# A change to a kernel

A Trainium2 kernel in raw Bass. Each change is traced through the code before it is run; then its result is given, and at the end why.

## The inputs

From the reference program:

~~~python
kernel_name = 'mk_xattn_ffn_d1_seqx_r8_8edb69'
~~~

The reference program's inputs, by name, type and shape:

~~~text
x: float32 [4, 256, 128]
ctx_1024: float32 [4, 512, 128]
L0_xattn_cos: float32 [512, 32]
L0_xattn_sin: float32 [512, 32]
L0_xattn_ln_lat_g: float32 [128]
L0_xattn_ln_lat_b: float32 [128]
L0_xattn_ln_ctx_g: float32 [128]
L0_xattn_ln_ctx_b: float32 [128]
L0_xattn_Wq: float32 [128, 1024]
L0_xattn_Wkv: float32 [128, 2048]
L0_xattn_Wo: float32 [1024, 128]
L0_xattn_bo: float32 [128]
L0_ffn_router_w: float32 [8, 128]
L0_ffn_w1: float32 [8, 256, 128]
L0_ffn_b1: float32 [8, 256]
L0_ffn_w2: float32 [8, 128, 256]
L0_ffn_b2: float32 [8, 128]
~~~

## The kernel

This version passes the check below. Parts that the changes do not touch are left out, as marked.

~~~python
from contextlib import ExitStack
import numpy as np
import concourse.bass as bass
from concourse import mybir
F32 = mybir.dt.float32
F32R = mybir.dt.float32r
U32 = mybir.dt.uint32
ALU = mybir.AluOpType
ACT = mybir.ActivationFunctionType
P = 128
B = 4
NQ = 256
NK = 512
D = 128
HEADS = 16
DH = 64
INNER = HEADS * DH
G = 4
GH = HEADS // G
PAIRS = HEADS // 2
KT = NK // P
QT = NQ // P
TOK = B * NQ
TT = TOK // P
E = 8
FF = 256
FT = E * FF // P
CH = 512
# ... lines 29 to 34 left out
WK_HI, WK_LO, WQ_HI, WQ_LO, WV_HI, WV_LO = (INNER * n for n in range(6))
W1_HI, W1_LO, W2_HI, W2_LO = (E * FF * n for n in range(4))
# ... lines 37 to 42 left out
def constants():
# ... lines 44 to 54 left out
    c[:, C_IOTA:] = np.tile(np.arange(E, dtype=np.float32), TT)
    return c
class Chain:
    def __init__(self, eng, sem, per_round):
        self.eng, self.sem, self.per, self.n, self.base = eng, sem, per_round, 0, 0
    def start(self, round_):
        self.base, self.n = round_ * self.per, 0
    def put(self, ins):
        self.n += 1
        ins.then_inc(self.sem, 1)
    def wait(self):
        self.eng.wait_ge(self.sem, self.base + self.n)
    def link(self, ins):
        self.put(ins)
        self.wait()
    def end(self):
        assert self.n == self.per, (self.n, self.per)
# ... lines 72 to 83 stand in the diff
X_AT, SLOTS = KT, B * KT + TT
def x_slot(t):
    return X_AT + t
# ... lines 87 to 93 stand in the diff
    q_scratch = nc.dram_tensor("q_scratch", [G, GH, DH, NQ], F32, kind="Internal").ap()
    with stack:
        def sb(name, shape, dt=F32):
            return stack.enter_context(nc.sbuf_tensor(name, shape, dt))
        def sem(name):
            return stack.enter_context(nc.semaphore(name))
        def flat(ap):
            return ap.rearrange("p a b -> p (a b)")
        w_split = sb("w_split", [P, 3 * E * FF], F32R)
        wo_sb = sb("wo_sb", [P, PAIRS, D])
        k_stack = sb("k_stack", [P, HEADS, NK], F32R)
        q_dup = sb("q_dup", [P, HEADS, NQ], F32R)
        q_lo = sb("q_lo", [P, PAIRS, NQ], F32R)
        v_sb = sb("v_sb", [P, KT, INNER])
        e_raw = sb("e_raw", [P, 2, KT * NQ])
        e_clip = sb("e_clip", [P, 4, KT * NQ])
        o_scaled = sb("o_scaled", [P, PAIRS, NQ])
        half_sum = sb("half_sum", [P, 2 * NQ])
        key_sum = sb("key_sum", [P, 8, NQ])
# ... lines 113 to 116 left out
        q_hi = sb("q_hi", [P, 2, NQ], F32R)
# ... lines 118 to 124 left out
        recip = sb("recip", [P, NQ])
        recip_hi = sb("recip_hi", [P, NQ], F32R)
# ... lines 127 to 137 left out
        sel_head = sb("sel_head", [P, PAIRS, P], F32R)
# ... lines 139 to 155 left out
        head_raw = flat(o_sb[:, 0:4, :])
        c_rows = cT_all[:].rearrange("p a (t d) -> p (a t) d", d=D)
        x_rows = xT_all[:].rearrange("p a (t d) -> p (a t) d", d=D)
        w1_raw = flat(cT_all[:])
        w2_raw = (flat(rope_c[:]), flat(rope_s[:]))
        exp_raw = flat(k_lo[:])[0:2 * E, :].bitcast(F32)
        h_norm = flat(k_hi[:]).bitcast(F32).rearrange("p (t d) -> p t d", d=D)
        hT = flat(xT_all[:])
        hT_hi = flat(q_dup[:, 0:4, :])
        hT_lo = flat(q_dup[:, 4:8, :])
        combT = flat(k_stack[0:2 * E, 0:2, :])
        sel_exp = flat(k_stack[0:2 * E, 2:4, :])
        b2_hi = q_dup[0:2 * E, 8, 0:D]
        b2_lo = q_dup[0:2 * E, 8, D:2 * D]
        mid_hi = k_stack[:, 4:4 + BUF, :]
        mid_lo = flat(q_lo[:]).rearrange("p (b n) -> p b n", n=CH)
        w2_lo = flat(k_stack[:, 8:12, :])
# ... lines 173 to 175 left out
        y_out = e_raw[:, 1, 0:CH].rearrange("p (t d) -> p t d", d=D)
        ps = [stack.enter_context(nc.psum_tensor(f"ps{n}", [P, 2, 512], F32)) for n in range(4)]
        def bank(n):
            return ps[n // 2][:, n % 2, :]
# ... lines 180 to 186 stand in the diff
        in_x0 = sem("in_x0")
        in_first = sem("in_first")
        in_qkv = [sem(f"in_qkv{n}") for n in range(3)]
        in_rope = sem("in_rope")
        in_more = sem("in_more")
        in_rest = sem("in_rest")
        in_up = sem("in_up")
        in_down = sem("in_down")
        in_exp = sem("in_exp")
        w_hi_done = sem("w_hi_done")
# ... lines 197 to 202 stand in the diff
        var_done = sem("var_done")
# ... lines 204 to 211 stand in the diff
        affine0x = sem("affine0x")
        affine = sem("affine")
        c_hi_done = sem("c_hi_done")
        split_done = sem("split_done")
# ... lines 216 to 220 left out
        k_stored = sem("k_stored")
        k_loaded = [sem(f"k_loaded{g}") for g in range(G)]
        q_filled = sem("q_filled")
        q_hi_done = sem("q_hi_done")
        q_lo_done = sem("q_lo_done")
        q_stored = sem("q_stored")
        q_loaded = [sem(f"q_loaded{g}") for g in range(G)]
        v_filled = sem("v_filled")
        v_done = sem("v_done")
# ... lines 230 to 264 left out
        mid_hi_done = sem("mid_hi_done")
        mid_lo_done = sem("mid_lo_done")
        down_done = sem("down_done")
# ... lines 268 to 273 left out
        def _(sp):
            sp.dma_start(c_rows[:, 0:KT, :], ctx_in[0].rearrange("(t p) d -> p t d", p=P)).then_inc(in_ctx0, 16)
            sp.dma_start(x_all[:, 0:QT, :], x[0].rearrange("(t p) d -> p t d", p=P)).then_inc(in_x0, 16)
            sp.dma_start(ident[:], consts[:, C_ID:C_ID + P]).then_inc(in_first, 16)
            sp.dma_start(vec_sb[:], vecs).then_inc(in_first, 16)
            sp.dma_start(w_raw[:, 0, :], wk).then_inc(in_qkv[0], 16)
            sp.dma_start(w_raw[:, 1, :], wq).then_inc(in_qkv[1], 16)
            sp.dma_start(cos_sb[:], cos_t).then_inc(in_rope, 16)
            sp.dma_start(sin_sb[:], sin_t).then_inc(in_rope, 16)
            sp.dma_start(w_raw[:, 2, :], wv).then_inc(in_qkv[2], 16)
            sp.dma_start(c_rows[:, KT:, :], ctx_in[1:].rearrange("b (t p) d -> p (b t) d", p=P)).then_inc(in_more, 16)
            sp.dma_start(x_all[:, QT:, :], x[1:].rearrange("b (t p) d -> p (b t) d", p=P)).then_inc(in_more, 16)
            rest = [
                (head_raw, consts[:, C_HEAD:C_HEAD + PAIRS * P]),
# ... lines 288 to 290 left out
                (iota[:].rearrange("p t e -> p (t e)"), consts[:, C_IOTA:C_IOTA + TT * E]),
                (b1_sb[:], b1_t), (router_sb[:], router_t), (b2_sb[0:E, :], b2), (b2_sb[E:2 * E, :], b2),
            ]
            for dst, src in rest:
                sp.dma_start(dst, src).then_inc(in_rest, 16)
            assert len(rest) == REST
            def move_group(n, g, keys_first=False):
                def store_queries():
                    sp.wait_ge(q_hi_done, n + 1)
                    sp.dma_start(q_scratch[g].rearrange("(a h) d q -> (h d) a q", a=2),
# ... lines 301 to 303 left out
                for part, hi, ready in ((k_hi, True, k_hi_done), (k_lo, False, k_lo_done)):
                    sp.wait_ge(ready, n + 1)
                    for odd in range(2):
                        at = 0 if hi != bool(odd) else DH
                        dst = k_scratch[g].rearrange("(jj jo) r s -> jo jj r s", jo=2)[odd, :, at:at + DH, :]
                        sp.dma_start(dst.rearrange("jj (r x) s -> jj r (x s)", x=2),
                                     flat(part[DH * odd:DH * odd + DH, :, :]).bitcast(F32)).then_inc(k_stored, 16)
# ... lines 311 to 323 stand in the diff
                for s in range(G):
                    move_group(b * G + AHEAD + s, (AHEAD + s) % G)
            sp.wait_ge(split_done, B)
            sp.wait_ge(c_hi_done, B)
            sp.dma_start(w1_raw, w1_t).then_inc(in_up, 16)
            move_group(B * G - 1, G - 1)
            for n in range(2):
                sp.dma_start(w2_raw[n], w2_t[:, n * 2 * NK:(n + 1) * 2 * NK]).then_inc(in_down, 16)
            sp.dma_start(exp_raw, consts[0:2 * E, C_EXP:C_EXP + E * P]).then_inc(in_exp, 16)
            for c in range(CHUNKS):
                sp.wait_ge(final_done, c + 1)
                sp.dma_start(out[c * CH // NQ:(c + 1) * CH // NQ].rearrange("b (t p) d -> p (b t) d", p=P),
                             y_out).then_inc(stored, 16)
            sp.wait_ge(stored, 16 * CHUNKS)
        @block.tensor
        def _(pe):
            mm = nc.tensor.matmul
            def three(dst, w, w_lo, m, m_lo, start=True, stop=True):
                mm(dst, w, m, start=start, stop=False)
                mm(dst, w_lo, m, start=False, stop=False)
                return mm(dst, w, m_lo, start=False, stop=stop)
            def turn(dst, rows):
                for t, row in enumerate(rows):
                    ins = nc.tensor.transpose(dst[:, t * P:(t + 1) * P], row, ident[:])
                return ins
# ... lines 349 to 357 left out
            def queries(n, g, to=QUERY_B):
                for pair in range(2):
                    at = (2 * g + pair) * P
                    ins = three(bank(to)[:, pair * NQ:(pair + 1) * NQ], w_split[:, WQ_HI + at:WQ_HI + at + P],
                                w_split[:, WQ_LO + at:WQ_LO + at + P], xT_hi[:], xT_lo[:])
                ins.then_inc(q_filled, 1)
            def values(n, g, half, to=None):
                to = VALUE_B[half] if to is None else to
# ... lines 366 to 375 left out
            def scores(b, h):
                g, odd = h // GH, h % 2
                if h % GH == 0:
                    pe.wait_ge(k_loaded[g], b * 16 + 16)
                    pe.wait_ge(q_loaded[g], b * 32 + 32)
                    pe.wait_ge(q_lo_done, b * G + g + 1)
                after(pe, exp_done, b * HEADS + h - 1)
                hi_rows = slice(DH * odd, DH * odd + DH)
                for kt in range(KT):
                    dst = ps[h % 2][:, kt // 2, (kt % 2) * NQ:(kt % 2) * NQ + NQ]
# ... lines 386 to 389 left out
            def weigh(b, pair):
                if pair % 2 == 0:
                    pe.wait_ge(v_done, b * 2 * G + pair + 2)
# ... lines 393 to 400 left out
            def sums(b, g):
                pe.wait_ge(in_rest, REST * 16)
                pe.wait_ge(ksum_done, b * HEADS + (g + 1) * GH)
                if g == 0:
                    after(pe, resid_done, b)
                for j in range(GH):
                    ins = mm(bank(5)[32 * j:32 * j + 32, 0:NQ], sel_sum[:, g, :], key_sum[:, (g * GH + j) % 8, :],
                             start=(g == 0), stop=(g == G - 1))
                ins.then_inc(sums_done, 1)
            def spread(b, k, banks):
                if k == 0:
                    pe.wait_ge(sel_done, 1)
# ... lines 413 to 416 left out
                for pair in (2 * k, 2 * k + 1):
                    dst = bank(banks[k])[:, (pair % 2) * NQ:(pair % 2) * NQ + NQ]
                    mm(dst, sel_head[:, pair, :], recip_hi[:], start=True, stop=False)
                    ins = mm(dst, sel_head[:, pair, :], recip_lo[:], start=False, stop=True)
                ins.then_inc(spread_done, 1)
            def project(b, scaled=o_scaled):
                pe.wait_ge(scaled_done, b * 4 + 4)
                for t in range(QT):
                    for pair in range(PAIRS):
                        ins = mm(bank(OUT_B)[:, t * D:(t + 1) * D], scaled[:, pair, t * P:(t + 1) * P],
# ... lines 427 to 441 stand in the diff
                if part == 0:
                    pe.wait_ge(hn_done, r + 1)
                    for i, t in enumerate(tiles):
                        ins = turn(bank(ROUTE_B[r])[:, i * P:], [h_norm[:, t, :]])
                    ins.then_inc(hT_filled, 1)
                if part == 1:
                    pe.wait_ge(hT_done, r + 1)
                    for i, t in enumerate(tiles):
                        ins = mm(bank(ROUTE_B[r])[:, i * E:(i + 1) * E], hT[:, t * P:(t + 1) * P], router_sb[:],
                                 start=True, stop=True)
                    ins.then_inc(logits_done, 1)
                if part == 2:
                    pe.wait_ge(comb_done, r + 1)
                    for i, t in enumerate(tiles):
                        ins = turn(bank(ROUTE_B[r])[0:2 * E, i * P:], [comb[:, t, :]])
                    ins.then_inc(combT_filled, 1)
            def batch(b, first=False, last=False):
                for p in range(PAIRS):
                    s, even = p // 2, p % 2 == 0
# ... lines 461 to 468 stand in the diff
                    scores(b, 2 * p)
# ... lines 470 to 486 stand in the diff
                        weigh(b - 1, PAIRS - 1)
                        sums(b - 1, G - 1)
                    if fill and not even:
                        pe.wait_ge(k_taken, n + 1)
                        values(n, g, 0)
                    if p == 2 and not first:
                        spread(b - 1, 1, SPREAD_B)
                    if p >= 1:
# ... lines 495 to 504 stand in the diff
                        pe.wait_ge(k_taken, n + 1)
                        queries(n, g)
# ... lines 507 to 523 stand in the diff
            pe.wait_ge(w_lo_done, 2)
            queries(0, 0, AHEAD_B[0][1])
            pe.wait_ge(w_lo_done, 3)
            pe.wait_ge(k_taken, 1)
            for n, (pair, q_bank, v_banks) in enumerate(AHEAD_B):
                after(pe, v_done, 2 * n - 1)
                values(n, n, 0, v_banks[0])
                if n == 0:
                    queries(1, 1, AHEAD_B[1][1])
                if n == 1:
                    pe.wait_ge(v_done, 2)
# ... lines 535 to 540 stand in the diff
            batch(B - 1, last=True)
            def spread_weights(m):
                c, e = divmod(m, E)
                after(pe, mid_done, 2 * m - 2)
                if e == 0:
                    pe.wait_ge(combT_done, c + 1)
                if m == 1:
                    pe.wait_ge(pv_taken, B * PAIRS)
                mm(bank(COMB_B[m % 2]), sel_exp[:, e * P:(e + 1) * P], combT[:, c * CH:(c + 1) * CH],
                   start=True, stop=True).then_inc(cb_filled, 1)
            def up(n):
                c, f = divmod(n, FT)
# ... lines 553 to 561 left out
                three(bank(UP_B[n % 2]), w_split[:, W1_HI + f * P:W1_HI + (f + 1) * P],
                      w_split[:, W1_LO + f * P:W1_LO + (f + 1) * P],
                      hT_hi[:, tok], hT_lo[:, tok]).then_inc(up_done, 1)
            def down(n):
                c, f = divmod(n, FT)
                if f == 0:
                    if c:
                        pe.wait_ge(resid_done, B)
# ... lines 570 to 579 stand in the diff
                turn(bank(TURNED_B), [yT[:, t * P:(t + 1) * P] for t in range(4)]).then_inc(yTT_done, 1)
            pe.wait_ge(w12_hi_done, 2)
            pe.wait_ge(w12_lo_done, 2)
            up(0)
            up(1)
            weigh(B - 1, PAIRS - 1)
            pe.wait_ge(b2_done, 1)
            pe.wait_ge(exp_done, B * HEADS - 1)
# ... lines 588 to 590 left out
            pe.wait_ge(exp_done, B * HEADS)
            for n in range(2, CHUNKS * FT + LAG):
                if n < CHUNKS * FT:
# ... lines 594 to 596 left out
                if n == 2:
                    sums(B - 1, G - 1)
                if n == FT + 1:
                    spread_weights(E)
                if n in SPREAD_AT:
                    for k in (0, 1, 2) if n == SPREAD_AT[0] else (3,):
                        spread(B - 1, k, SPREAD_LAST_B)
                if n == PROJECT_AT:
                    project(B - 1, o_scaled_last)
                if n in ROUTE_AT:
                    route(1, ROUTE_AT.index(n))
# ... lines 608 to 611 left out
        def _(act):
            copy = nc.scalar.copy
            def affine_rows(dst, src, gain):
                return nc.scalar.activation(dst, src, ACT.Identity, bias=vec_sb[:, gain + 1:gain + 2],
                                            scale=vec_sb[:, gain:gain + 1])
            def context_hi(nb):
                after(act, v_filled, nb * 2 * G)
                copy(cT_hi[:], cT_all[:, bass.ds(nb, 1), :].rearrange("p a k -> p (a k)")).then_inc(c_hi_done, 1)
            def affine_more(i):
# ... lines 621 to 627 stand in the diff
                after(act, k_stored, n * 64)
                copy(flat(k_hi[:]), flat(rope_c[:])).then_inc(k_hi_done, 1)
            def queries_hi(n, at=QUERY_B):
                act.wait_ge(q_filled, n + 1)
                after(act, q_stored, n * 16)
                copy(flat(q_hi[:]), bank(at)).then_inc(q_hi_done, 1)
            def values_out(n, g, half, at=None):
# ... lines 635 to 637 left out
                copy(v_sb[:, 2 * half:2 * half + 2, g * w:(g + 1) * w],
                     bank(at).rearrange("p (t n) -> p t n", t=2)).then_inc(v_done, 1)
            def exps(b, h):
                act.wait_ge(scores_done, b * HEADS + h + 1)
                after(act, clip_done, b * HEADS + h - 1)
                nc.scalar.activation(e_raw[:, h % 2, :], flat(ps[h % 2][:, :, :]), ACT.Exp,
                                     scale=SCALE).then_inc(exp_done, 1)
            def take(b, pair):
                act.wait_ge(pv_done, b * PAIRS + pair + 1)
                after(act, scaled_done, (b - 1) * 4 + pair // 2 + 1)
                copy(o_sb[:, pair, :], bank(4)[:, 0:NQ]).then_inc(pv_taken, 1)
            def route(r, part):
                t0, t1 = ROUTES[r]
                cols = slice(t0 * P, t1 * P)
                if part == 1:
                    act.wait_ge(hT_done, r + 1)
                    copy(hT_hi[:, cols], hT[:, cols]).then_inc(hT_hi_done, 1)
                if part == 2:
                    act.wait_ge(combT_filled, r + 1)
                    w = (t1 - t0) * P
                    copy(combT[:, cols], bank(ROUTE_B[r])[0:2 * E, 0:w]).then_inc(combT_done, 1)
            def w12_hi(start, half, raw):
                at = start + half * 2 * NK
                copy(w_split[:, at:at + 2 * NK], raw).then_inc(w12_hi_done, 1)
            def batch(b, first=False, last=False):
                for p in range(PAIRS):
                    s, even = p // 2, p % 2 == 0
# ... lines 665 to 688 stand in the diff
                    if fill and not even:
                        values_out(n, g, 1)
# ... lines 691 to 698 stand in the diff
                    if last and p in (4, 5):
                        act.wait_ge(in_down, 32)
                        w12_hi(W2_HI, p - 4, w2_raw[p - 4])
                    if last and p == 4:
                        route(0, 1)
                    if last and p == 6:
                        route(0, 2)
            def weight_hi(i):
                act.wait_ge(in_qkv[i], 16)
                at = (WK_HI, WQ_HI, WV_HI)[i]
                copy(w_split[:, at:at + INNER], w_raw[:, i, :]).then_inc(w_hi_done, 1)
# ... lines 710 to 713 left out
            affine_rows(cT_all[:, 0, :], bank(0), 2).then_inc(affine0, 1)
# ... lines 715 to 717 left out
            keys_hi(0)
            queries_hi(0, AHEAD_B[0][1])
            for n, (pair, q_bank, v_banks) in enumerate(AHEAD_B):
                values_out(n, n, 0, v_banks[0])
# ... lines 722 to 727 stand in the diff
                batch(b)
            batch(B - 1, last=True)
            def gelu(n):
                f = n % FT
                act.wait_ge(up_done, n + 1)
                after(act, mid_done, n - BUF + 1)
                nc.scalar.activation(act_out[:, n % BUF, :], bank(UP_B[n % 2]), ACT.Gelu,
                                     bias=b1_sb[:, f:f + 1]).then_inc(gelu_done, 1)
            def part(n):
                act.wait_ge(mid_done, n + 1)
                after(act, down_done, n - BUF + 1)
                copy(mid_hi[:, n % BUF, :], mid[n % BUF]).then_inc(mid_hi_done, 1)
            def result(c):
                act.wait_ge(down_done, (c + 1) * FT)
                after(act, yTT_done, c)
                copy(yT, bank(RESULT_B[c])).then_inc(yT_done, 1)
            gelu(0)
            gelu(1)
            take(B - 1, PAIRS - 1)
            part(0)
            for n in range(2, CHUNKS * FT + 1):
                if n < CHUNKS * FT:
# ... lines 750 to 759 left out
        def _(dve):
            v = nc.vector
            pro = Chain(dve, dve_pro, 0)
            attn = Chain(dve, dve_attn, ATTN)
            rt = Chain(dve, dve_route, 0)
            def norm_stats(chain, rows, at, twice=False):
                n = len(rows)
                for t in range(n):
                    chain.put(v.bn_stats(stats[:, at + t, :], rows[t]))
                chain.wait()
                for t in range(n):
                    chain.put(v.bn_aggr(mv[:, at + t, :], stats[:, at + t, :]))
                chain.wait()
                if twice:
                    return v.tensor_scalar(var_eps[:, at:at + n], mv[:, at:at + n, 1], 1 + EPS, EPS * EPS,
                                           ALU.mult, ALU.add)
                return v.tensor_scalar(var_eps[:, at:at + n], mv[:, at:at + n, 1], EPS, None, ALU.add)
            def normalise(dst, src, t):
                return v.tensor_scalar(dst, src, mv[:, t, 0:1], rstd[:, t:t + 1], ALU.subtract, ALU.mult)
# ... lines 779 to 787 left out
            def rotate(n, pair=KEY_B):
                dve.wait_ge(k_filled, n + 1)
                after(dve, k_hi_done, n)
                after(dve, k_lo_done, n)
                both = ps[pair][:, :, :]
                v.tensor_tensor(rope_c[:], both, cos_sb[:].unsqueeze(1).to_broadcast([P, 2, NK]),
                                ALU.mult).then_inc(dve_rope, 1)
                v.tensor_tensor(rope_s[:], both, sin_sb[:].unsqueeze(1).to_broadcast([P, 2, NK]),
                                ALU.mult).then_inc(k_taken, 1)
            def rotate_sum(n):
                dve.wait_ge(dve_rope, 2 * n + 1)
                dve.wait_ge(k_taken, n + 1)
                v.tensor_tensor(rope_c[:, 0, :], rope_c[:, 0, :], rope_s[:, 1, :], ALU.subtract).then_inc(dve_rope, 1)
                v.tensor_tensor(rope_c[:, 1, :], rope_c[:, 1, :], rope_s[:, 0, :], ALU.add).then_inc(rope_done, 1)
# ... lines 802 to 807 left out
            def queries_lo(n, g, at=QUERY_B):
                dve.wait_ge(q_hi_done, n + 1)
                v.tensor_tensor(flat(q_lo[:, 2 * g:2 * g + 2, :]), bank(at), flat(q_hi[:]).bitcast(F32),
                                ALU.subtract).then_inc(q_lo_done, 1)
# ... lines 812 to 817 left out
            def reciprocals(b):
# ... lines 819 to 822 left out
                v.tensor_tensor(recip_lo[:], recip[:], recip_hi[:].bitcast(F32), ALU.subtract).then_inc(recip_done, 1)
            def scale(b, k, banks, scaled=o_scaled):
                dve.wait_ge(spread_done, b * 4 + k + 1)
                dve.wait_ge(pv_taken, b * PAIRS + PAIRS)
                if k == 0:
                    after(dve, y_done, b)
                    if scaled is o_scaled_last:
                        dve.wait_ge(pv_done, B * PAIRS)
                        dve.wait_ge(ksum_done, B * HEADS)
                v.tensor_tensor(flat(scaled[:, 2 * k:2 * k + 2, :]), bank(banks[k]),
                                flat(o_sb[:, 2 * k:2 * k + 2, :]), ALU.mult).then_inc(scaled_done, 1)
            def residual(b):
# ... lines 835 to 838 left out
                v.tensor_tensor(rows, rows, bo_sb[:].unsqueeze(1).to_broadcast([P, QT, D]), ALU.add).then_inc(resid_done, 1)
                attn.end()
            def route(r, part):
                t0, t1 = ROUTES[r]
                n = t1 - t0
                tiles, cols = slice(t0, t1), slice(t0 * P, t1 * P)
                if part == "stats":
                    dve.wait_ge(resid_done, (B // 2, B)[r])
                    norm_stats(rt, [x_all[:, t, :] for t in range(t0, t1)], t0).then_inc(rvar_done, 1)
                if part == "norm":
                    dve.wait_ge(k_stored, B * G * 64)
# ... lines 850 to 855 left out
                if part == "turned":
                    dve.wait_ge(hT_filled, r + 1)
                    v.tensor_copy(hT[:, cols], bank(ROUTE_B[r])[:, 0:n * P]).then_inc(hT_done, 1)
# ... lines 859 to 863 left out
                if part == "choose":
# ... lines 865 to 872 left out
                    for t in range(t0, t1):
                        rt.put(v.max_index(idx8[:, t, :], max8[:, t, :], logits[:, t, :]))
                    rt.wait()
                    rt.link(v.tensor_copy(idx_f[:, tiles, :], idx8[:, tiles, 0:2]))
                    for i, one in enumerate((one1, one2)):
                        rt.put(v.tensor_tensor(one[:, tiles, :], iota[:, tiles, :],
                                               idx_f[:, tiles, i:i + 1].to_broadcast([P, n, E]), ALU.is_equal))
                if part == "weigh":
                    dve.wait_ge(gap_exp, r + 1)
                    rt.link(v.tensor_scalar(top[:, 2, tiles], top[:, 1, tiles], 1.0, None, ALU.add))
                    rt.link(v.reciprocal(top[:, 3, tiles], top[:, 2, tiles]))
                    rt.link(v.tensor_tensor(top[:, 4, tiles], top[:, 1, tiles], top[:, 3, tiles], ALU.mult))
                    for i, one in enumerate((one1, one2)):
                        rt.put(v.tensor_tensor(one[:, tiles, :], one[:, tiles, :],
                                               top[:, 3 + i, tiles].unsqueeze(2).to_broadcast([P, n, E]), ALU.mult))
                    rt.wait()
                    rt.link(v.tensor_tensor(one1[:, tiles, :], one1[:, tiles, :], one2[:, tiles, :], ALU.add))
                    rt.link(v.tensor_copy(comb[:, tiles, 0:E].bitcast(F32R), one1[:, tiles, :]))
                    v.tensor_tensor(comb[:, tiles, E:2 * E], one1[:, tiles, :], comb[:, tiles, 0:E],
                                    ALU.subtract).then_inc(comb_done, 1)
            def batch(b, first=False, last=False):
                for p in range(PAIRS):
                    s, even = p // 2, p % 2 == 0
                    fill = not last or s == 0
# ... lines 897 to 907 stand in the diff
                        scale(b - 1, 2, SPREAD_B)
                    if p or not first:
                        clip(b, 2 * p + 1)
                    if p in (2, 3) and not first:
                        scale(b - 1, (1, 3)[p - 2], SPREAD_B)
                    if fill and even:
                        rotate_sum(n)
                    if p == 0 and not first:
                        reciprocals(b - 1)
                    if fill and even:
                        queries_lo(n, g)
                        keys_lo(n)
                    if p == 1 and not last:
                        if first:
                            dve.wait_ge(affine, 2)
                        split(b + 1)
                    if p == 1 and not first:
                        scale(b - 1, 0, SPREAD_B)
                    if p == 3 and not first:
                        residual(b - 1)
                    if last and p == 1:
                        route(0, "stats")
                    if last and p == 2:
                        route(0, "norm")
                    if last and p == 3:
                        w12_lo(0, w_split[:, W1_LO:W1_LO + 2 * NK], w1_raw[:, 0:2 * NK], W1_HI)
                    if last and p == 4:
                        w12_lo(1, w_split[:, W1_LO + 2 * NK:W1_LO + 4 * NK], w1_raw[:, 2 * NK:], W1_HI + 2 * NK)
                        route(0, "turned")
                    if last and p == 5:
# ... lines 938 to 940 left out
                    if last and p in (6, 7):
                        half = p - 6
                        w12_lo(2 + half, w2_lo[:, half * 2 * NK:(half + 1) * 2 * NK], w2_raw[half],
                               W2_HI + half * 2 * NK)
                    if last and p == 6:
                        dve.wait_ge(in_exp, 16)
                        rt.put(v.tensor_copy(sel_exp, exp_raw))
                        rt.link(v.tensor_copy(b2_hi, b2_sb[:]))
                        v.tensor_tensor(b2_lo, b2_sb[:], b2_hi.bitcast(F32), ALU.subtract).then_inc(b2_done, 1)
            def w12_lo(i, dst, raw, hi):
                dve.wait_ge(w12_hi_done, i + 1)
                v.tensor_tensor(dst, raw, w_split[:, hi:hi + 2 * NK].bitcast(F32), ALU.subtract).then_inc(w12_lo_done, 1)
            def weight_lo(i):
                hi, lo = ((WK_HI, WK_LO), (WQ_HI, WQ_LO), (WV_HI, WV_LO))[i]
# ... lines 955 to 960 stand in the diff
            norm_stats(pro, [x_all[:, t, :] for t in range(QT)], X_AT, twice=True).then_inc(var_done, 1)
            dve.wait_ge(rstd_done, 1)
            for t in range(KT):
                ins = normalise(c_rows[:, t, :], c_rows[:, t, :], t)
                if t < KT - 1:
                    pro.put(ins)
            ins.then_inc(norm0_done, 1)
            dve.wait_ge(rstd_done, 2)
            for t in range(QT):
                ins = normalise(x_rows[:, t, :], x_all[:, t, :], x_slot(t))
                if t < QT - 1:
                    pro.put(ins)
# ... lines 973 to 976 left out
            v.tensor_scalar(xT_all[:, 0, :], bank(1)[:, 0:NQ], vec_sb[:, 0:1], vec_sb[:, 1:2], ALU.mult,
# ... lines 978 to 983 left out
            rotate(0, AHEAD_B[0][0])
            rotate_sum(0)
            weight_lo(2)
            keys_lo(0)
            queries_lo(0, 0, AHEAD_B[0][1])
            rotate(1, AHEAD_B[1][0])
# ... lines 990 to 1006 stand in the diff
            with dve.Fori(1, B - 1) as b:
                batch(b)
            batch(B - 1, last=True)
            def weigh_mid(n):
                dve.wait_ge(gelu_done, n + 1)
                dve.wait_ge(cb_filled, n // 2 + 1)
                after(dve, mid_hi_done, n - BUF + 1)
                after(dve, mid_lo_done, n - BUF + 1)
                v.tensor_tensor(mid[n % BUF], act_out[:, n % BUF, :], bank(COMB_B[n // 2 % 2]),
                                ALU.mult).then_inc(mid_done, 1)
            def finish(c):
                dve.wait_ge(yTT_done, c + 1)
                after(dve, stored, 16 * c)
                t0 = c * CH // P
                v.tensor_tensor(y_out, x_all[:, t0:t0 + CH // P, :],
                                bank(TURNED_B).rearrange("p (t d) -> p t d", d=D), ALU.add).then_inc(final_done, 1)
            for n in range(CHUNKS * FT):
                weigh_mid(n)
                if n == 1:
                    reciprocals(B - 1)
                if n in SPREAD_AT:
                    for k in (0, 1, 2) if n == SPREAD_AT[0] else (3,):
                        scale(B - 1, k, SPREAD_LAST_B, o_scaled_last)
                if n == PROJECT_AT:
                    residual(B - 1)
                    route(1, "stats")
                if n == PROJECT_AT + 1:
                    route(1, "norm")
                if n == ROUTE_AT[0]:
                    route(1, "turned")
                if n == ROUTE_AT[1]:
# ... lines 1038 to 1044 stand in the diff
            finish(CHUNKS - 1)
        @block.gpsimd
        def _(pool):
            own = Chain(pool, pool_pro, 0)
            nc.gpsimd.memset(minus_half[:], -0.5).then_inc(const_done, 1)
            nc.gpsimd.memset(euler[:], float(np.exp(1.0))).then_inc(const_done, 1)
            pool.wait_ge(const_done, 2)
            def power(count, at, n, sem_in=var_done, sem_out=rstd_done):
                pool.wait_ge(sem_in, count)
                nc.gpsimd.tensor_tensor(rstd[:, at:at + n], var_eps[:, at:at + n], minus_half[:, at:at + n],
                                        ALU.pow).then_inc(sem_out, 1)
            def normalise(dst, src, t):
                return nc.gpsimd.tensor_scalar(dst, src, mv[:, t, 0:1], rstd[:, t:t + 1], ALU.subtract, ALU.mult)
            def add_keys(b, h):
# ... lines 1059 to 1061 left out
                n = 2 * NQ
# ... lines 1063 to 1065 left out
                nc.gpsimd.tensor_tensor(key_sum[:, h % 8, :], half_sum[:, 0:NQ], half_sum[:, NQ:n],
                                        ALU.add).then_inc(ksum_done, 1)
            def normalise_more(rows):
                for i, row in enumerate(rows):
                    ins = normalise(*row)
                    if i < len(rows) - 1:
                        own.put(ins)
# ... lines 1073 to 1081 stand in the diff
                        gap(0)
            def gap(r):
                t0, t1 = ROUTES[r]
                pool.wait_ge(gap_done, r + 1)
                nc.gpsimd.tensor_tensor(top[:, 1, t0:t1], euler[:, t0:t1], top[:, 0, t0:t1], ALU.pow).then_inc(gap_exp, 1)
# ... lines 1087 to 1096 stand in the diff
            batch(B - 1, last=True)
            for n in range(CHUNKS * FT):
                if n == PROJECT_AT + 1:
                    power(2, ROUTES[1][0], TT // 2, rvar_done, rrstd_done)
                if n == ROUTE_AT[1]:
                    gap(1)
                pool.wait_ge(mid_hi_done, n + 1)
                after(pool, down_done, n - BUF + 1)
                nc.gpsimd.tensor_tensor(mid_lo[:, n % BUF, :], mid[n % BUF], mid_hi[:, n % BUF, :].bitcast(F32),
# ... lines 1106 to 1140 left out
~~~

## The check

Each version is built for the chip and then run in the instruction-level simulator with its race detector on. The run must end, and the outputs must be finite and agree with the reference within bounds. A version can fail by a data race, a semaphore race, a deadlock, NaN or inf, wrong values, a read of memory that it has not written, or a refusal by the build. The simulator fills memory that was never written with NaN and refuses most reads of bytes that still belong to an earlier tile.

## Change 1, to the kernel above

~~~diff
--- before.py
+++ after.py
@@ -72,12 +72,13 @@
 def after(eng, sem, count):
     if not isinstance(count, int) or count > 0:
         eng.wait_ge(sem, count)
+WARM = (24, 14, 50)
 REST = 9
 ATTN = 3
 AHEAD = 3
 SPREAD_AT = (4, 5)
 PROJECT_AT = 6
-ROUTE_AT = (10, 12, 15)
+ROUTE_AT = (10, 12, 16)
 FINISH_AT = 22
 LAG = 4
 BUF = 4
@@ -87,7 +88,7 @@
 def c_slot(t):
     return t if t < KT else TT + t
 ROUTES = ((0, TT // 2), (TT // 2, TT))
-MORE = (("c", KT, 2 * KT), ("x", QT, 3 * QT), ("c", 2 * KT, 3 * KT), ("x", 3 * QT, TT), ("c", 3 * KT, B * KT))
+MORE = (("c", KT, 2 * KT), ("x", QT, 3 * QT), ("x", 3 * QT, TT), ("c", 2 * KT, 3 * KT), ("c", 3 * KT, B * KT))
 def build(nc, x, ctx_in, cos_t, sin_t, vecs, wk, wq, wv, wo, bo, router_t, w1_t, b1_t, w2_t, b2, consts, out):
     stack = ExitStack()
     k_scratch = nc.dram_tensor("k_scratch", [G, GH, P, NK], F32, kind="Internal").ap()
@@ -180,7 +181,7 @@
         KEY_B, QUERY_B, VALUE_B = 3, 6, (7, 6)
         AHEAD_B = ((3, 2, (3, 6)), (0, 7, (3, 6)), (2, 7, (3, 2)))
         SPREAD_B, SPREAD_LAST_B, OUT_B = (5, 5, 5, 5), (5, 2, 3, 5), 5
-        TURN_B = 5
+        TURN_B = (5, 5, 5, 7, 7)
         COMB_B, UP_B, RESULT_B, TURNED_B = (1, 4), (6, 7), (0, 5), 2
         ROUTE_B = (6, 3)
         in_ctx0 = sem("in_ctx0")
@@ -197,6 +198,7 @@
         w_lo_done = sem("w_lo_done")
         sel_done = sem("sel_done")
         const_done = sem("const_done")
+        zeros_done = sem("zeros_done")
         dve_pro = sem("dve_pro")
         dve_split = sem("dve_split")
         dve_rope = sem("dve_rope")
@@ -204,8 +206,8 @@
         rstd_done = sem("rstd_done")
         norm0_done = sem("norm0_done")
         pool_pro = sem("pool_pro")
-        c1_done = sem("c1_done")
         more_done = sem("more_done")
+        more_ctx_done = sem("more_ctx_done")
         turned0 = sem("turned0")
         turned = sem("turned")
         affine0 = sem("affine0")
@@ -311,13 +313,13 @@
                     if hi and keys_first:
                         store_queries()
                 heads = slice(g * GH, (g + 1) * GH)
-                sp.wait_ge(k_stored, (n + 1) * 64)
-                sp.dma_start(k_stack[:, heads, :].bitcast(F32),
-                             k_scratch[g].rearrange("h r s -> r h s")).then_inc(k_loaded[g], 16)
                 sp.wait_ge(q_stored, (n + 1) * 16)
                 for side in range(2):
                     sp.dma_start(q_dup[DH * side:DH * side + DH, heads, :].bitcast(F32),
                                  q_scratch[g].rearrange("h d q -> d h q")).then_inc(q_loaded[g], 16)
+                sp.wait_ge(k_stored, (n + 1) * 64)
+                sp.dma_start(k_stack[:, heads, :].bitcast(F32),
+                             k_scratch[g].rearrange("h r s -> r h s")).then_inc(k_loaded[g], 16)
             for n in range(AHEAD):
                 move_group(n, n, keys_first=(n == 0))
             with sp.Fori(0, B - 1) as b:
@@ -427,15 +429,18 @@
                                  wo_sb[:, pair, :], start=(pair == 0), stop=(pair == PAIRS - 1))
                 ins.then_inc(y_done, 1)
             def turn_more(i):
+                if i < 3:
+                    pe.wait_ge(more_done, (1, 2, 2)[i])
+                else:
+                    pe.wait_ge(more_ctx_done, i - 2)
+                    pe.wait_ge(v_done, 2 * (AHEAD + i - 1) + 1)
                 if i == 0:
-                    pe.wait_ge(c1_done, 1)
                     pe.wait_ge(k_taken, AHEAD)
-                else:
-                    pe.wait_ge(more_done, (1, 2, 2, 3)[i - 1])
+                elif i < 3:
                     pe.wait_ge(affine, i)
                 rows, t0, t1 = MORE[i]
                 src = c_rows if rows == "c" else x_rows
-                turn(bank(TURN_B), [src[:, t, :] for t in range(t0, t1)]).then_inc(turned, 1)
+                turn(bank(TURN_B[i]), [src[:, t, :] for t in range(t0, t1)]).then_inc(turned, 1)
             def route(r, part):
                 t0, t1 = ROUTES[r]
                 tiles = range(t0, t1)
@@ -461,8 +466,6 @@
                     fill = not last or s == 0
                     n, g = b * G + AHEAD + s, (AHEAD + s) % G
                     open_batch[0] = b + 1
-                    if first and p == 3:
-                        turn_more(4)
                     late = p == 2
                     if first and p == 0:
                         pe.wait_ge(k_taken, 2)
@@ -470,17 +473,21 @@
                     if first and p == 0:
                         pe.wait_ge(v_done, 2 * AHEAD)
                         scores(b, 1)
-                        pe.wait_ge(q_lo_done, 2)
-                        queries(2, 2, AHEAD_B[2][1])
                         pe.wait_ge(q_lo_done, 3)
+                    if first and p == 6:
+                        pe.wait_ge(affine, 4)
                     if fill and even and not late:
                         keys(n, g)
-                    if p == 4:
+                    if p == 4 and not last:
                         sums(b, 0)
+                    if p == 4 and last:
+                        project(b - 1)
                     if p == 3 and not first:
                         spread(b - 1, 2, SPREAD_B)
                     if p or not first:
                         scores(b, 2 * p + 1)
+                    if p == 4 and last:
+                        sums(b, 0)
                     if fill and even and late:
                         keys(n, g)
                     if p == 0 and not first:
@@ -495,10 +502,10 @@
                         weigh(b, p - 1)
                     if p in (1, 3) and not first:
                         spread(b - 1, (0, 3)[p // 2], SPREAD_B)
-                    if first and p in (1, 2):
-                        turn_more((1, 3)[p - 1])
+                    if first and p == 1:
+                        turn_more(1)
                     if first and p == 3:
-                        pe.wait_ge(affine, 5)
+                        pe.wait_ge(affine, 3)
                     if not even and p > 3:
                         sums(b, (p - 3) // 2)
                     if fill and even:
@@ -507,17 +514,25 @@
                     if fill and not even:
                         pe.wait_ge(q_lo_done, n + 1)
                         values(n, g, 1)
-                    if p == 3 and not first:
+                    if p == 3 and not first and not last:
                         project(b - 1)
-                    if first and p in (0, 1):
-                        turn_more((0, 2)[p])
+                    if first and p in (0, 1, 5, 7):
+                        turn_more({0: 0, 1: 2, 5: 3, 7: 4}[p])
+                    if first and p == 7:
+                        pe.wait_ge(affine, 5)
                     if last and p in (3, 5, 6):
                         route(0, (3, 5, 6).index(p))
+            def keep_warm(n, to):
+                for _ in range(n):
+                    mm(bank(to)[:, 0:NQ], recip_hi[:, 0:P], recip_hi[:], start=True, stop=True)
+            pe.wait_ge(zeros_done, 1)
+            keep_warm(WARM[0], 7)
             pe.wait_ge(in_first, 32)
             pe.wait_ge(norm0_done, 1)
             turn(bank(0), [c_rows[:, t, :] for t in range(KT)]).then_inc(turned0, 1)
             pe.wait_ge(norm0_done, 2)
             turn(bank(1), [x_rows[:, t, :] for t in range(QT)]).then_inc(turned0, 1)
+            keep_warm(WARM[1], 7)
             pe.wait_ge(w_lo_done, 1)
             for n, (pair, q_bank, v_banks) in enumerate(AHEAD_B):
                 keys(n, n, pair)
@@ -535,6 +550,10 @@
                 if n == 2:
                     pe.wait_ge(q_lo_done, 1)
                 values(n, n, 1, v_banks[1])
+            pe.wait_ge(v_done, 2 * AHEAD - 1)
+            keep_warm(WARM[2], 3)
+            pe.wait_ge(q_lo_done, 2)
+            queries(2, 2, AHEAD_B[2][1])
             batch(0, first=True)
             with pe.Fori(1, B - 1) as b:
                 batch(b)
@@ -570,10 +589,12 @@
                     tok = slice(c * CH, (c + 1) * CH)
                     mm(bank(RESULT_B[c]), b2_hi, combT[:, tok], start=True, stop=False)
                     mm(bank(RESULT_B[c]), b2_lo, combT[:, tok], start=False, stop=False)
+                hi = w_split[:, W2_HI + f * P:W2_HI + (f + 1) * P]
+                pe.wait_ge(mid_hi_done, n + 1)
+                mm(bank(RESULT_B[c]), hi, mid_hi[:, n % BUF, :], start=False, stop=False)
+                mm(bank(RESULT_B[c]), w2_lo[:, f * P:(f + 1) * P], mid_hi[:, n % BUF, :], start=False, stop=False)
                 pe.wait_ge(mid_lo_done, n + 1)
-                three(bank(RESULT_B[c]), w_split[:, W2_HI + f * P:W2_HI + (f + 1) * P],
-                      w2_lo[:, f * P:(f + 1) * P], mid_hi[:, n % BUF, :],
-                      mid_lo[:, n % BUF, :], start=False, stop=(f == FT - 1)).then_inc(down_done, 1)
+                mm(bank(RESULT_B[c]), hi, mid_lo[:, n % BUF, :], start=False, stop=(f == FT - 1)).then_inc(down_done, 1)
             def turn_result(c):
                 pe.wait_ge(yT_done, c + 1)
                 after(pe, final_done, c)
@@ -621,7 +642,7 @@
                 rows, t0, t1 = MORE[i]
                 act.wait_ge(turned, i + 1)
                 dst = (cT_all if rows == "c" else xT_all)[:].rearrange("p b k -> p (b k)")
-                affine_rows(dst[:, t0 * P:t1 * P], bank(TURN_B)[:, 0:(t1 - t0) * P],
+                affine_rows(dst[:, t0 * P:t1 * P], bank(TURN_B[i])[:, 0:(t1 - t0) * P],
                             2 if rows == "c" else 0).then_inc(affine, 1)
             def keys_hi(n):
                 act.wait_ge(rope_done, n + 1)
@@ -665,24 +686,21 @@
                     fill = not last or s == 0
                     n, g = b * G + AHEAD + s, (AHEAD + s) % G
                     exps(b, 2 * p)
+                    if p == 2 and not first:
+                        take(b, 0)
                     exps(b, 2 * p + 1)
                     if first and p == 0:
-                        queries_hi(2, AHEAD_B[2][1])
                         keys_hi(2)
-                    if first and p == 3:
-                        affine_more(4)
                     if p == 1 and not last and not first:
                         context_hi(b + 1)
                     if fill and not even:
                         values_out(n, g, 0)
                     if p == 0 and not first:
                         take(b - 1, PAIRS - 1)
-                    if p == 2 and not first:
-                        take(b, 0)
                     if p > 1 or p == 1 and first:
                         take(b, p - 1)
-                    if first and p in (1, 2):
-                        affine_more((1, 3)[p - 1])
+                    if first and p == 1:
+                        affine_more(1)
                     if fill and even:
                         queries_hi(n)
                         keys_hi(n)
@@ -691,8 +709,8 @@
                     if p == 1 and first:
                         act.wait_ge(affine, 2)
                         context_hi(b + 1)
-                    if first and p in (0, 1):
-                        affine_more((0, 2)[p])
+                    if first and p in (0, 1, 5, 7):
+                        affine_more({0: 0, 1: 2, 5: 3, 7: 4}[p])
                     if last and p in (2, 3):
                         act.wait_ge(in_up, 16)
                         w12_hi(W1_HI, p - 2, w1_raw[:, (p - 2) * 2 * NK:(p - 1) * 2 * NK])
@@ -722,6 +740,9 @@
                 values_out(n, n, 1, v_banks[1])
             keys_hi(1)
             queries_hi(1, AHEAD_B[1][1])
+            act.wait_ge(in_rest, REST * 16)
+            copy(flat(sel_head[:]), head_raw).then_inc(sel_done, 1)
+            queries_hi(2, AHEAD_B[2][1])
             batch(0, first=True)
             act.wait_ge(affine, 5)
             with act.Fori(1, B - 1) as b:
@@ -897,11 +918,19 @@
                     n, g = b * G + AHEAD + s, (AHEAD + s) % G
                     clip(b, 2 * p)
                     if first and p == 0:
-                        rotate(2, AHEAD_B[2][0])
                         clip(b, 1)
-                        rotate_sum(2)
-                        queries_lo(2, 2, AHEAD_B[2][1])
                         keys_lo(2)
+                    if first and p == 3:
+                        norm_stats(pro, [c_rows[:, t, :] for t in range(2 * KT, B * KT)],
+                                   c_slot(2 * KT)).then_inc(var_done, 1)
+                    if first and p in (5, 7):
+                        dve.wait_ge(rstd_done, 5)
+                        t0 = {5: 2, 7: 3}[p] * KT
+                        for t in range(t0, t0 + KT):
+                            ins = normalise(c_rows[:, t, :], c_rows[:, t, :], c_slot(t))
+                            if t < t0 + KT - 1:
+                                pro.put(ins)
+                        ins.then_inc(more_ctx_done, 1)
                     if fill and even:
                         rotate(n)
                     if p == 3 and not first:
@@ -955,6 +984,8 @@
                 dve.wait_ge(w_hi_done, i + 1)
                 v.tensor_tensor(w_split[:, lo:lo + INNER], w_raw[:, i, :], w_split[:, hi:hi + INNER].bitcast(F32),
                                 ALU.subtract).then_inc(w_lo_done, 1)
+            pro.link(v.memset(recip[:], 0.0))
+            v.tensor_copy(recip_hi[:], recip[:]).then_inc(zeros_done, 1)
             dve.wait_ge(in_ctx0, 16)
             norm_stats(pro, [c_rows[:, t, :] for t in range(KT)], 0).then_inc(var_done, 1)
             dve.wait_ge(in_x0, 16)
@@ -990,17 +1021,12 @@
             rotate_sum(1)
             dve.wait_ge(in_more, 32)
             norm_stats(pro, [x_all[:, t, :] for t in range(QT, TT)], x_slot(QT), twice=True).then_inc(var_done, 1)
-            norm_stats(pro, [c_rows[:, t, :] for t in range(KT, B * KT)], c_slot(KT)).then_inc(var_done, 1)
+            norm_stats(pro, [c_rows[:, t, :] for t in range(KT, 2 * KT)], c_slot(KT)).then_inc(var_done, 1)
             keys_lo(1)
             queries_lo(1, 1, AHEAD_B[1][1])
-            dve.wait_ge(rstd_done, 4)
-            for t in range(KT, 2 * KT):
-                ins = normalise(c_rows[:, t, :], c_rows[:, t, :], c_slot(t))
-                if t < 2 * KT - 1:
-                    pro.put(ins)
-            ins.then_inc(c1_done, 1)
-            dve.wait_ge(in_rest, REST * 16)
-            v.tensor_copy(flat(sel_head[:]), head_raw).then_inc(sel_done, 1)
+            rotate(2, AHEAD_B[2][0])
+            rotate_sum(2)
+            queries_lo(2, 2, AHEAD_B[2][1])
             dve.wait_ge(w_lo_done, 3)
             batch(0, first=True)
             dve.wait_ge(affine, 5)
@@ -1038,7 +1064,7 @@
                     route(1, "choose")
                 if n == ROUTE_AT[1] + 1:
                     route(1, "weigh")
-                if n == ROUTE_AT[1] + 2:
+                if n == ROUTE_AT[0] + 1:
                     route(1, "split")
                 if n == FINISH_AT:
                     finish(0)
@@ -1073,9 +1099,9 @@
                 ins.then_inc(more_done, 1)
             def batch(b, first=False, last=False):
                 for h in range(HEADS):
-                    if first and h == 4:
-                        normalise_more([(c_rows[:, t, :], c_rows[:, t, :], c_slot(t)) for t in range(3 * KT, B * KT)])
                     add_keys(b, h)
+                    if first and h == 7:
+                        power(5, c_slot(2 * KT), 2 * KT)
                     if last and h == 3:
                         power(1, 0, ROUTES[0][1], rvar_done, rrstd_done)
                     if last and h == 10:
@@ -1087,10 +1113,10 @@
             power(1, 0, KT)
             power(2, X_AT, QT)
             power(3, x_slot(QT), TT - QT)
-            power(4, c_slot(KT), (B - 1) * KT)
+            power(4, c_slot(KT), KT)
             pool.wait_ge(rstd_done, 4)
+            normalise_more([(c_rows[:, t, :], c_rows[:, t, :], c_slot(t)) for t in range(KT, 2 * KT)])
             normalise_more([(x_rows[:, t, :], x_all[:, t, :], x_slot(t)) for t in range(QT, TT)])
-            normalise_more([(c_rows[:, t, :], c_rows[:, t, :], c_slot(t)) for t in range(2 * KT, 3 * KT)])
             batch(0, first=True)
             with pool.Fori(1, B - 1) as b:
                 batch(b)
~~~

### Trace

1. Hunks in order.
 - Constants: `WARM` added; `ROUTE_AT[2]` 15 to 16.
 - `MORE` swaps entries 2 and 3; `TURN_B` becomes per-entry banks (5,5,5,7,7).
 - Semaphores: `zeros_done` and `more_ctx_done` replace `c1_done`.
 - SP: `move_group` loads `q_dup` before waiting for `k_stored` and loading `k_stack`.
 - PE: `turn_more` waits; batch 0 placement of turns; last-batch `project` moves to p=4; warming matmuls on banks 7, 7, 3; `queries(2)` moves before batch 0; `down` splits its waits.
 - ACT: `take(b,0)` earlier, `sel_head` copy arrives, `queries_hi(2)` moves, `affine_more` moves.
 - DVE: zeros, group 2 rotation early, context statistics and normalisation inside batch 0, route "split" at n=11.
 - Pool: context 1 and x normalised first, `power(5)` after h=7.

2. Warming operands: who writes `recip_hi`? DVE runs `pro.link(v.memset(recip[:], 0.0))`, then `tensor_copy(recip_hi[:], recip[:])` with `zeros_done`; PE waits for 1. Stationary is [128,128], moving [128,256], output 256 fp32 columns in one bank. The F32R buffer is written through its own dtype. `reciprocals(0)` overwrites it only downstream of batch 0's sums, later on the PE than all 88 warm matmuls.

3. Warming banks. Bank 7 is untouched by other engines before `keys(0)`, also PE. The third burst uses bank 3, last holding `values(2,2,0)`. ACT drains halves in order, so `v_done` = 5 is exactly that half. Scores(0,1) on banks 2 and 3 waits for `v_done` 6. Engines meanwhile read bank 2 or banks 4, 5, 0, 1; no shared bank.

4. Does the early group 2 close a cycle? PE `queries(2)` into bank 7 waits `q_lo_done` 2, which DVE gives in `queries_lo(1)`, before `rotate(2)`. `queries_hi(2)` waits `q_filled` 3 and `q_stored` 32. SP reaches the second query store after group 0's parts, needing `k_lo_done` 1, long issued. `rotate(2)` waits `k_filled` 3, `k_hi_done` 2, `k_lo_done` 2; `keys_lo(1)` stands before it. In batch 0, ACT does `keys_hi(2)` after exps 0 and 1, and DVE `keys_lo(2)` after clips 0 and 1; neither exp waits for group 2's `k_hi` or `k_lo`. Keys(3) takes banks 6 and 7 after `q_lo_done` 3.

5. `sel_head`: ACT waits `in_rest` 144 and copies 8*128 = 1024 columns from `o_sb[:,0:4,:]`, 4*256 = 1024. The later `take(0,0)` overwrites `o_sb` on ACT's own FIFO, and depends on later exps. The removed DVE wait on `in_rest` also covered `bo_sb`, `iota` and `b2_sb`. Residual uses `bo_sb` after `project`, and PE's `sums` waits `in_rest` first; the other uses are in the last batch or after it. PE's `sel_done` wait still counts one increment.

6. Pool and slots. `power(4, c_slot(KT)=12, 4)` fills slots 12..15. x uses 4..11. The late call uses 16..23; SLOTS is 24. `more_done` 1 is context 1, 2 is x. `turn_more` 0,1,2 wait 1,2,2, matching the new `MORE`. The bank 5 turns wait `k_taken` 3, then affine 1, 2; sums at p=4 follow `affine` 3 at p=3.

7. Late context. DVE p=3 raises `var_done` to 5 between clips 6 and 7. Pool does add_keys(7), then power, `rstd_done` 5. DVE p=5 waits for that after clip 10; add_keys(7) needs clip 7, already issued. No circle. Rows 8..11 at p=5, 12..15 at p=7, raising `more_ctx_done` to 1 and 2; `turn_more` 3 and 4 wait 1 and 2.

8. Bank 7 for those turns. i=3 waits `v_done` 2*5+1 = 11, group 5 half 0, filled at p=5 in bank 7. i=4 waits 13, group 6. Keys(6) at p=6 would overwrite bank 7; `pe.wait_ge(affine, 4)` precedes it. At the end of p=7 `affine` 5 is awaited. ACT orders values_out first, then `affine_more(3)` or `(4)`. Batch 2's context is first split in batch 1, after `affine` 5.

9. SP reorder: can the `q_dup` load overtake readers? The loop waiting `k_hi_done` and `k_lo_done` at n+1 still stands before it. Keys(n) were issued by PE after the last scores of those heads (for g=0, late keys at p=2 follow scores 4 and 5; heads 0..3 are done). The `q_stored` wait guards the scratch data, and `k_stored` still guards the key load.

10. `take(b,0)` before exps(b,5): it needs `pv_done` 8b+1 from PE p=1 and `scaled_done` 4(b-1)+1. DVE's scale(b-1,0) at p=1 needs spread 0 from PE p=1, clip 3 and, in middle batches, split after ACT's context copy at p=1. None needs exps 5.

11. Last batch: DVE residual(2) sits at p=3, but `project(2)` is now PE p=4. Does PE need DVE past residual first? PE p=3 `route(0,0)` needs `hn_done` 1, prepared by DVE p=2. Scores(3,8) need exp 7, whose clip prerequisite is clip 6. Project needs scale 3, which DVE issues before residual. Then residual gives `resid_done` 3, and sums(3,0), after scores 9, waits for it. Exps 8 needs clip 7, also before residual. Bank 5 passes spread, project, residual, sums in order. No cycle.

12. `down`: the two products with `mid_hi` wait `mid_hi_done` n+1; the third waits `mid_lo_done`. `w2_lo` was written by DVE before `weigh_mid(0)`, which feeds `mid_hi_done` through ACT. The order of products is unchanged.

13. Route 1. "split" at DVE n=11 follows "turned" at n=10, and weigh_mid(11) precedes both needs of n=11. It waits on ACT's part 1, whose position is in left-out lines; its own body is left out too. Placed by n=12, ACT needs at most `mid_done` 12, available. It touches columns 512..1023 of `hT_lo`, read only from up(16). PE part 2 at n=16 still precedes `spread_weights(8)` at 17. ACT's part 2 position is left out; if it came after part(16) there would be a circle, since part(16) needs cb 9. The printed lines do not show that.

14. Weighing: every printed count and bank closes. The riskiest new access is the turn into bank 7 in batch 0, closed by `pe.wait_ge(v_done, 2 * (AHEAD + i - 1) + 1)` and `pe.wait_ge(affine, 4)`. The residual risk is ACT's unseen route placement. The forecast is a pass.

Verdict before the run: it passes the check (chance of passing: 77 in 100).

### Result

The version passed the check.

## Why change 1 passed

A near version failed with a data race:

~~~text
PsumBankConflict: PSUM bank conflict (core 0): PE WRITE(ps3) and the earlier Activation READ(ps3) both use PSUM bank 7, partitions 0-31, and nothing orders them: the earlier instruction is Activation instruction #49 and engine PE is only synchronized with Activation instructions through #47.
Prior Instruction I-2209 : ACT TensorCopy wait:S[v_filled]>=11 out=[dt.float32@v_sb_set+256:[[4096, 128], [1024, 2], [1, 256]]] in=[dt.float32@ps3_set+512:[[1024, 128], [1, 512]]]  update:S[v_done]++1
[cut]
~~~

From that version to this one:

~~~diff
--- before.py
+++ after.py
@@ -434,5 +434,5 @@
                 else:
                     pe.wait_ge(more_ctx_done, i - 2)
-                    pe.wait_ge(v_done, 2 * (AHEAD + i - 2) + 1)
+                    pe.wait_ge(v_done, 2 * (AHEAD + i - 1) + 1)
                 if i == 0:
                     pe.wait_ge(k_taken, AHEAD)
@@ -475,4 +475,6 @@
                         scores(b, 1)
                         pe.wait_ge(q_lo_done, 3)
+                    if first and p == 6:
+                        pe.wait_ge(affine, 4)
                     if fill and even and not late:
                         keys(n, g)
@@ -517,6 +519,4 @@
                     if first and p in (0, 1, 5, 7):
                         turn_more({0: 0, 1: 2, 5: 3, 7: 4}[p])
-                    if first and p == 5:
-                        pe.wait_ge(affine, 4)
                     if first and p == 7:
                         pe.wait_ge(affine, 5)
~~~

The most fragile place is the late context turn that now shares bank 7 with the value projections (`TURN_B = (5, 5, 5, 7, 7)`, `VALUE_B` = (7, 6)). At p=5 of batch 0 PE runs `values(5, g, 0)` into bank 7, ACT copies it out, and PE then turns context rows 8..11 into the same bank. PE order does not order PE against ACT's read.

`pe.wait_ge(v_done, 2 * (AHEAD + i - 1) + 1)` does. Group n's first half is `v_done` 2n+1, so i=3 waits for 11 (group 5) and i=4 for 13 (group 6). The near version waited for 9 and 11, one group early. Its message names an ACT copy with `wait:S[v_filled]>=11`, updating `v_done` and reading bank 7: group 5's first half. The PE writer is cut; likely `turn_more(3)`.

The way out is closed too: `affine` 4 is awaited before `keys(6)` writes banks 6 and 7, and `affine` 5 at the end of p=7. Moving the `affine` 4 wait from p=5 to p=6 leaves it before that write.

The rule comes from the message and the PSUM skill page: two engines on one bank and quadrant must be ordered. The page gives that collision as a hardware error on trn2; this pair on a chip is not run.

The trace in hindsight. The forecast was right, decided by step 8, whose 11 and 13 recount correctly. Step 11 is false in "Scores(3,8) need exp 7": `b * HEADS + h - 1` is 55, seven exps of batch 3, so exps 0..6. Its "whose clip prerequisite is clip 6" is false too: `exps(3, 7)` waits for `clip_done` 54, clips 0..5 at one increment per clip. Its "Exps 8 needs clip 7" is false likewise: the wait is 55, clips 0..6. All three true needs are weaker, so its conclusion stands. Step 3 is false in "Engines meanwhile read bank 2 or banks 4, 5, 0, 1": `queries_hi(1, AHEAD_B[1][1])` and `queries_lo(1, 1, AHEAD_B[1][1])` also read bank 7; the burst writes bank 3, so nothing breaks. Step 13 rested on ACT's left-out route placement; the pass settles that doubt for the simulator.

To carry over. When a PSUM bank gets an extra user between two existing uses, compute the semaphore count that the last reader on another engine raises, by group index, and check that the next bank writer also waits for the new user's reader.
